# A change to a kernel

A Trainium2 kernel in Tile for eight cores. Each change is traced through the code before it is run; then its result is given, and at the end why.

## The inputs

From the reference program:

~~~python
kernel_name = 'mk_xattn_ffn_d2_seqx_r8_ca89b7'
~~~

The reference program's inputs, by name, type and shape, before any split over the cores:

~~~text
x: bfloat16 [64, 128, 128]
fside_BxSxS_0: bfloat16 [64, 128, 128]
ctx_1024: bfloat16 [64, 120, 128]
L0_xattn_Wq: bfloat16 [128, 128]
L0_xattn_bq: bfloat16 [128]
L0_xattn_Wk: bfloat16 [128, 128]
L0_xattn_bk: bfloat16 [128]
L0_xattn_Wv: bfloat16 [128, 128]
L0_xattn_bv: bfloat16 [128]
L0_xattn_Wp: bfloat16 [128, 128]
L0_xattn_bp: bfloat16 [128]
L0_ffn_wqkv: bfloat16 [24, 128]
L0_ffn_w1: bfloat16 [8, 704, 128]
L0_ffn_w2: bfloat16 [8, 128, 352]
L1_xattn_W_q: bfloat16 [128, 128]
L1_xattn_b_q: bfloat16 [128]
L1_xattn_W_k: bfloat16 [128, 128]
L1_xattn_b_k: bfloat16 [128]
L1_xattn_W_v: bfloat16 [128, 128]
L1_xattn_b_v: bfloat16 [128]
L1_xattn_W_o: bfloat16 [128, 128]
L1_xattn_b_o: bfloat16 [128]
L1_ffn_Wg: bfloat16 [8, 128]
L1_ffn_bg: bfloat16 [8]
L1_ffn_W1: bfloat16 [8, 64, 128]
L1_ffn_W2: bfloat16 [8, 128, 64]
~~~

## The kernel

This version passes the check below.

~~~python
from concourse import mybir
F32 = mybir.dt.float32
BF = mybir.dt.bfloat16
F16 = mybir.dt.float16
FR = mybir.dt.float32r
ACT = mybir.ActivationFunctionType
ALU = mybir.AluOpType
AX = mybir.AxisListType
EP = mybir.EngineType
NB = 8
S = 128
D = 128
SM = 120
H = 16
E0 = 8
F0 = 352
CAP = 64
SPIN = 368
EPS = 1e-5
SC = 8 ** -0.5
SHIFT = 6.0
FCH = [(0, 128), (128, 128), (224, 128)]
def input_shard_spec():
    b = (("core_a", "core_b", "hbm"), None, None)
    return {"x": b, "fside_BxSxS_0": b, "ctx_1024": b}
def kernel(tc, ins, outs):
    nc = tc.nc
    V, A, G, T, SY = nc.vector, nc.scalar, nc.gpsimd, nc.tensor, nc.sync
    out = outs[0]
    with (
        tc.sbuf_pool(name="cst", bufs=1) as cp,
        tc.sbuf_pool(name="wk", bufs=2) as wp,
        tc.psum_pool(name="pS", bufs=2) as pS,
        tc.psum_pool(name="pO", bufs=2) as pO,
        tc.psum_pool(name="pM", bufs=2) as pM,
    ):
        xin = [cp.tile([S, 4, D], BF, name="xin%d" % h) for h in range(2)]
        cxi = cp.tile([SM, NB, D], BF, name="cxi")
        wq = cp.tile([D, D], BF, name="wq")
        wk = cp.tile([D, D], BF, name="wk")
        wv = cp.tile([D, D], BF, name="wv")
        wpj = cp.tile([D, D], BF, name="wpj")
        brows = cp.tile([128, D], BF, name="brows")
        wrt = cp.tile([32, D], BF, name="wrt")
        fsT = cp.tile([D, NB, S], BF, name="fsT")
        cxT = cp.tile([D, NB, SM], BF, name="cxT")
        w1T = cp.tile([D, E0, 2 * F0], BF, name="w1T")
        w2T = cp.tile([128, 3, E0, D], BF, name="w2T")
        be = cp.tile([2, D], BF, name="be")
        warm1 = cp.tile([128, 1], F32, name="warm1")
        l1T = cp.tile([D, 4, D], BF, name="l1T")
        u1T = cp.tile([D, 4, 128], BF, name="u1T")
        u2T = cp.tile([128, 4, D], BF, name="u2T")
        junk = cp.tile([128, 512], BF, name="junk")
        V.memset(junk[:], 0.0)
        V.memset(brows[:], 0.0)
        V.memset(warm1[:], 0.0)
        A.activation(warm1[:], warm1[:], ACT.Exp)
        def row(eng, i, n, w=D, dst=brows):
            eng.dma_start(out=dst[i:i + 1, 0:w], in_=ins[n][:].rearrange("(o d) -> o d", o=1))
        def tload(dst, src):
            SY.dma_start_transpose(out=dst, in_=src)
        SY.dma_start(out=xin[0][:, 0, :], in_=ins["x"][0, :, :])
        SY.dma_start(out=xin[0][:, 1:4, :], in_=ins["x"][1:4, :, :].rearrange("b p d -> p b d"))
        A.dma_start(out=wk[:], in_=ins["L0_xattn_Wk"][:, :])
        A.dma_start(out=wq[:], in_=ins["L0_xattn_Wq"][:, :])
        row(A, 0, "L0_xattn_bq", dst=be)
        row(A, 1, "L0_xattn_bk", dst=be)
        tload(fsT[:].rearrange("d b q -> d (b q)"), ins["fside_BxSxS_0"][:, :, :].rearrange("b p d -> (b p) d"))
        A.dma_start(out=wv[:], in_=ins["L0_xattn_Wv"][:, :])
        tload(cxT[:].rearrange("d b q -> d (b q)"), ins["ctx_1024"][:, :, :].rearrange("b p d -> (b p) d"))
        SY.dma_start(out=cxi[:], in_=ins["ctx_1024"][:, :, :].rearrange("b p d -> p b d"))
        row(SY, 2, "L0_xattn_bv")
        SY.dma_start(out=wpj[:], in_=ins["L0_xattn_Wp"][:, :])
        row(SY, 3, "L0_xattn_bp")
        SY.dma_start(out=xin[1][:], in_=ins["x"][4:8, :, :].rearrange("b p d -> p b d"))
        SY.dma_start(out=wrt[0:24, :], in_=ins["L0_ffn_wqkv"][:, :])
        SY.dma_start(out=wrt[24:32, :], in_=ins["L1_ffn_Wg"][:, :])
        for i, n in ((4, "L1_xattn_b_q"), (5, "L1_xattn_b_k"), (6, "L1_xattn_b_v"), (7, "L1_xattn_b_o")):
            row(SY, i, n)
        row(SY, 8, "L1_ffn_bg", 8)
        for i, n in enumerate(["W_k", "W_v", "W_q", "W_o"]):
            tload(l1T[:, (1, 2, 0, 3)[i], :], ins["L1_xattn_" + n][:, :])
        tload(w1T[:].rearrange("d e f -> d (e f)"), ins["L0_ffn_w1"][:, :, :].rearrange("e f d -> (e f) d"))
        for c, (f0, fn) in enumerate(FCH):
            tload(w2T[:fn, c, :, :].rearrange("f e h -> f (e h)"), ins["L0_ffn_w2"][:, :, f0:f0 + fn].rearrange("e h f -> (e h) f"))
        tload(u1T[:].rearrange("d c r -> d (c r)"), ins["L1_ffn_W1"][:, :, :].rearrange("e r d -> (e r) d"))
        u2i = cp.tile([D, E0, 64], BF, name="u2i")
        SY.dma_start(out=u2i[:], in_=ins["L1_ffn_W2"][:, :, :].rearrange("e d r -> d e r"))
        ident = cp.tile([128, 128], BF, name="ident")
        identf = cp.tile([128, 128], F32, name="identf")
        mhalf = cp.tile([128, 4], F32, name="mhalf")
        G.memset(identf[:], 1.0)
        G.affine_select(out=identf[:], in_=identf[:], pattern=[[-1, 128]], compare_op=ALU.is_equal, fill=0.0, base=0, channel_multiplier=1)
        V.memset(mhalf[:], -0.5)
        hmg = cp.tile([128, 4, 4], F32, name="hmg")
        G.memset(hmg[:], 1.0)
        G.affine_select(out=hmg[:], in_=hmg[:], pattern=[[-8, 4], [-32, 4]], compare_op=ALU.is_ge, fill=0.0, base=0, channel_multiplier=1)
        G.affine_select(out=hmg[:], in_=hmg[:], pattern=[[8, 4], [32, 4]], compare_op=ALU.is_ge, fill=0.0, base=7, channel_multiplier=-1)
        V.tensor_copy(ident[:], identf[:])
        hm = cp.tile([128, 4], F32, name="hm")
        V.tensor_reduce(hm[:], hmg[:], axis=AX.X, op=ALU.add)
        vf = cp.tile([S, NB, H, 9], F16, name="vf")
        vc = cp.tile([SM, NB, H, 9], F16, name="vc")
        v1 = cp.tile([SM, NB, H, 9], BF, name="v1")
        wq32 = cp.tile([D, D], F32, name="wq32")
        wp32 = cp.tile([D, D], F32, name="wp32")
        V.tensor_copy(wq32[:], wq[:])
        warm = pS.tile([128, 2, 512], F32, name="S")
        def spin(n):
            for k in range(n):
                T.matmul(warm[:, k % 2, :], lhsT=junk[:, 0:128], rhs=junk[:], start=True, stop=True)
        def tpose(dst, srcs, evac=None, rows=128, cols=128, dt=BF):
            n = len(srcs)
            pt = pM.tile([128, n, 128], dt, name="M")
            idn = ident if dt == BF else identf
            for i, s in enumerate(srcs):
                p = s.shape[0]
                T.transpose(pt[:s.shape[1], i, :p], s, idn[:p, :p])
            (evac or V.tensor_copy)(dst, pt[:rows, :, :cols])
        def ln_norm(src, xn, i0, i1, pool=0):
            n = i1 - i0
            st = wp.tile([128, n, 6], F32, name="st%d" % n)
            mv = wp.tile([128, n, 2], F32, name="mv%d" % n)
            for i in range(n):
                V.bn_stats(st[:, i, :], src[:, i0 + i, :])
            for i in range(n):
                V.bn_aggr(mv[:, i, :], st[:, i, :])
            rs = wp.tile([128, n], F32, name="rs%d" % n)
            nm = wp.tile([128, n], F32, name="nm%d" % n)
            e = G if pool else V
            e.tensor_scalar(rs[:], mv[:, :, 1], EPS, None, op0=ALU.add)
            G.tensor_tensor(rs[:], rs[:], mhalf[:, :n], op=ALU.pow)
            if pool:
                G.tensor_tensor(nm[:], mv[:, :, 0], rs[:], op=ALU.mult)
                G.tensor_scalar(nm[:], nm[:], -1.0, None, op0=ALU.mult)
            else:
                V.scalar_tensor_tensor(nm[:], in0=mv[:, :, 0], scalar=-1.0, in1=rs[:], op0=ALU.mult, op1=ALU.mult)
            for i in range(n):
                e.tensor_scalar(xn[:, i0 + i, :], src[:, i0 + i, :], rs[:, i:i + 1], nm[:, i:i + 1], op0=ALU.mult, op1=ALU.add)
        def make_q(xnT, w, bi, dt, nm, i, pool=False):
            qp = pM.tile([128, 1, S], F32, name="M")
            T.matmul(qp[:, 0, :], lhsT=w, rhs=xnT[:, i, :], start=True, stop=True)
            qb = wp.tile([128, 4, S], dt, name="qb" + nm, tag="qb", bufs=5)
            mb = hm[:].rearrange("p (j o) -> p j o", o=1).to_broadcast([128, 4, S])
            if pool:
                qs = wp.tile([128, 1, S], F32, name="qs")
                V.tensor_scalar(qs[:], qp[:], bcol[:, bi:bi + 1], None, op0=ALU.add)
                G.tensor_tensor(qb[:], qs[:].to_broadcast([128, 4, S]), mb, op=ALU.mult)
            else:
                V.scalar_tensor_tensor(qb[:], in0=qp[:].to_broadcast([128, 4, S]), scalar=bcol[:, bi:bi + 1], in1=mb, op0=ALU.add, op1=ALU.mult)
            return qb
        def bias_mm(o, i, n, stop=False, start=False, rep=1):
            r = brows[:, :n] if rep == 1 else brows[:, :n].rearrange("p (o n) -> p o n", o=1).to_broadcast([128, rep, n])
            T.matmul(o, lhsT=ident[:, i:i + 1].to_broadcast([128, o.shape[0]]), rhs=r, start=start, stop=stop, skip_group_check=True)
        def v_proj(dst, xT, n, w, bi, hf):
            vp = pM.tile([128, 4, D], F32, name="M")
            bias_mm(vp[:n], bi, D, start=True, rep=4)
            for i in range(4):
                T.matmul(vp[:n, i, :], lhsT=xT[:, 4 * hf + i, :], rhs=w, start=False, stop=True, skip_group_check=True)
            V.tensor_copy(dst[:, 4 * hf:4 * hf + 4, :, 0:8], vp[:n].rearrange("p b (h e) -> p b h e", e=8))
        xr = [cp.tile([S, 4, D], F32, name="xr%d" % h) for h in range(2)]
        xo = [cp.tile([S, 2, D], BF, name="xo%d" % q) for q in range(4)]
        rds = [cp.tile([128, NB, H], F32, name="rd%d" % l) for l in range(2)]
        qbs, pts, ops, ob = {}, {}, {}, [None]
        def score(l, b, k):
            kT, kn, va = KT[l][k // 2]
            if k % 2 == 0:
                pts[l, b, k // 2] = wp.tile([128, H, S], BF if l else F16, name="P%d%d" % (k // 2, l), tag="P%d" % (k // 2))
            P, qb, gg = pts[l, b, k // 2], qbs[l, b], k % 2
            sp = pS.tile([128, 2, 512], F32, name="S")
            for g2 in range(2):
                g = 2 * gg + g2
                T.matmul(sp[:kn, g2, :], lhsT=kT[32 * g:32 * g + 32, b, :], rhs=qb[32 * g:32 * g + 32, :, :].rearrange("p j q -> p (j q)"), start=True, stop=True)
            A.activation(P[:kn, 8 * gg:8 * gg + 8, :].rearrange("p h q -> p (h q)"), sp[:kn, :, :].rearrange("p g n -> p (g n)"), ACT.Exp, scale=SC, bias=0.0 if l else -SHIFT)
        def pv(l, b, ti, h0, h1):
            if ti == 0 and h0 == 0 and l:
                ob[0] = pO.tile([128, 512], F32, name="O")
            if ti == 0 and h0 == 0:
                ops[l, b] = ob[0][:, 0:9 * H].rearrange("p (h e) -> p h e", e=9)
            kT, kn, va = KT[l][ti]
            for h in range(h0, h1):
                T.matmul(ops[l, b][:, h, :], lhsT=pts[l, b, ti][:kn, h, :], rhs=va[:kn, b, h, :], start=ti == 0 and h == 0, stop=ti == len(KT[l]) - 1, skip_group_check=True)
        def norm(l, b):
            op, rd = ops[l, b], rds[l][:, b, :]
            V.reciprocal(rd, op[:, :, 8])
            on = wp.tile([128, H, 8], BF if l else F32, name="on%d" % l)
            V.tensor_tensor(on[:], op[:, :, 0:8], rd.rearrange("p (h o) -> p h o", o=1).to_broadcast([128, H, 8]), op=ALU.mult)
            ops[l, b] = on
        def turn(l, b):
            dt = BF if l else F32
            oT = wp.tile([128, 1, 128], dt, name="oT%d" % l)
            tpose(oT[:], [ops[l, b][:].rearrange("p h e -> p (h e)")], dt=dt)
            ops[l, b] = oT
        def proj(l, b):
            hf, i = b // 4, b % 4
            res = xr[hf] if l else xin[hf]
            yp = pM.tile([128, D], F32, name="M")
            bias_mm(yp[:], 7 if l else 3, D, start=True)
            T.matmul(yp[:], lhsT=ops[l, b][:, 0, :], rhs=l1T[:, 3, :] if l else wp32[:], start=False, stop=True, skip_group_check=True)
            V.tensor_tensor(xr[hf][:, i, :], yp[:], res[:, i, :], op=ALU.add)
        def ln_pair(q, dt, pool=0):
            xn = wp.tile([128, 2, D], dt, name="xn" if dt == BF else "xnf")
            ln_norm(xr[q // 2][:, 2 * (q % 2):2 * (q % 2) + 2, :], xn, 0, 2, pool)
            return xn
        def turn_pair(xn, dt):
            xnT = wp.tile([D, 2, S], dt, name="xnT" if dt == BF else "xnTf")
            tpose(xnT[:], [xn[:, i, :] for i in range(2)], dt=dt)
            return xnT
        def top2(lg):
            m8 = wp.tile([128, 2, 8], F32, name="m8")
            for i in range(2):
                V.max(m8[:, i, :], lg[:, i, :])
            t = wp.tile([128, 2, 2], F32, name="gt2")
            V.tensor_tensor(t[:, :, 0], m8[:, :, 0], m8[:, :, 1], op=ALU.subtract)
            A.activation(t[:, :, 0], t[:, :, 0], ACT.Tanh, scale=0.5)
            V.tensor_scalar(t[:, :, 1], t[:, :, 0], -0.5, 0.5, op0=ALU.mult, op1=ALU.add)
            mk = wp.tile([128, 2, 8], BF, name="mk")
            V.tensor_tensor(mk[:], lg[:], m8[:, :, 1:2].to_broadcast([128, 2, 8]), op=ALU.is_ge)
            g = wp.tile([128, 2, 8], F32, name="g")
            V.tensor_tensor(g[:], lg[:], m8[:, :, 0:1].to_broadcast([128, 2, 8]), op=ALU.is_ge)
            V.tensor_tensor(g[:], g[:], t[:, :, 0:1].to_broadcast([128, 2, 8]), op=ALU.mult)
            V.tensor_tensor(g[:], g[:], t[:, :, 1:2].to_broadcast([128, 2, 8]), op=ALU.add)
            gb = wp.tile([128, 2, 8], BF, name="gb")
            V.tensor_tensor(gb[:], g[:], mk[:], op=ALU.mult)
            return mk, gb
        def router(xnT, tanh_exp):
            rp = pM.tile([128, 2, 24], F32, name="M")
            for i in range(2):
                T.matmul(rp[:, i, :], lhsT=xnT[:, i, :], rhs=wrT32[:], start=True, stop=True)
            r = wp.tile([128, 2, 24], F32, name="r")
            V.tensor_copy(r[:], rp[:])
            p = wp.tile([128, 2, 8, 8], F32, name="rp")
            V.tensor_tensor(p[:], r[:, :, 0:8].rearrange("p b (e o) -> p b e o", o=1).to_broadcast([128, 2, 8, 8]),
                            r[:, :, 8:16].rearrange("p b (o j) -> p b o j", o=1).to_broadcast([128, 2, 8, 8]), op=ALU.mult)
            m = wp.tile([128, 2, 8], F32, name="rm")
            V.tensor_reduce(m[:], p[:], axis=AX.X, op=ALU.max)
            V.tensor_tensor(p[:], p[:], m[:].rearrange("p b (e o) -> p b e o", o=1).to_broadcast([128, 2, 8, 8]), op=ALU.subtract)
            pf = p[:].rearrange("p b e j -> p (b e j)")
            if tanh_exp:
                A.activation(pf, pf, ACT.Tanh, scale=0.5)
                u = wp.tile([128, 128], F32, name="rq")
                V.tensor_scalar(u[:], pf, -1.0, 1.0, op0=ALU.mult, op1=ALU.add)
                V.reciprocal(u[:], u[:])
                V.scalar_tensor_tensor(pf, in0=pf, scalar=1.0, in1=u[:], op0=ALU.add, op1=ALU.mult)
            else:
                A.activation(pf, pf, ACT.Exp)
            z = wp.tile([128, 2, 8], F32, name="rs2")
            V.tensor_reduce(z[:], p[:], axis=AX.X, op=ALU.add)
            V.tensor_tensor(p[:], p[:], r[:, :, 16:24].rearrange("p b (o j) -> p b o j", o=1).to_broadcast([128, 2, 8, 8]), op=ALU.mult)
            n = wp.tile([128, 2, 8], F32, name="rn")
            V.tensor_reduce(n[:], p[:], axis=AX.X, op=ALU.add)
            V.reciprocal(z[:], z[:])
            V.tensor_tensor(n[:], n[:], z[:], op=ALU.mult)
            return top2(n)
        xgs, ogTs, hss = {}, {}, {}
        def dispatch(q, tanh_exp, pool, actcopy):
            hf, o, c = q // 2, 2 * (q % 2), {}
            if q % 2 == 0:
                xgs[hf] = wp.tile([D, E0, 4, CAP], BF, name="xg")
                ogTs[hf] = wp.tile([128, 4, 4, 128], BF, name="ogT")
            def d0():
                c["xn"] = ln_pair(q, F32, pool)
                c["xb"] = wp.tile([128, 2, D], BF, name="xb")
                G.tensor_copy(c["xb"][:], c["xn"][:])
            def d1():
                c["xnT"] = turn_pair(c["xn"], F32)
            def d2():
                c["mk"], c["gb"] = router(c["xnT"], tanh_exp)
            def d3():
                mk = c["mk"][:].rearrange("p b e -> p (b e)")
                rp = pM.tile([128, 16], F32, name="M")
                T.matmul(rp[:], lhsT=tri[:], rhs=mk, start=True, stop=True)
                rk = wp.tile([128, 16], BF, name="rk")
                V.scalar_tensor_tensor(rk[:], in0=mk, scalar=-256.0, in1=rp[:], op0=ALU.mult, op1=ALU.add)
                oh = c["oh"] = wp.tile([128, CAP, 16], BF, name="oh")
                V.tensor_tensor(oh[:], iot[:], rk[:].rearrange("p (o b) -> p o b", o=1).to_broadcast([128, CAP, 16]), op=ALU.is_equal)
                og = c["og"] = wp.tile([128, CAP, 16], BF, name="og")
                V.tensor_tensor(og[:], oh[:], c["gb"][:].rearrange("p b e -> p (b e)").rearrange("p (o b) -> p o b", o=1).to_broadcast([128, CAP, 16]), op=ALU.mult)
            def d4(i):
                gp = pM.tile([128, E0, CAP], F32, name="M")
                T.matmul(gp[:], lhsT=c["xb"][:, i, :], rhs=c["oh"][:, :, 8 * i:8 * i + 8].rearrange("p s e -> p e s"), start=True, stop=True)
                (A.copy if actcopy else V.tensor_copy)(xgs[hf][:, :, o + i, :], gp[:])
            def d5():
                pt = pM.tile([128, 2, 4, 128], BF, name="M")
                for i in range(2):
                    for pr in range(4):
                        for e2 in range(2):
                            T.transpose(pt[64 * e2:64 * e2 + 64, i, pr, :], c["og"][:, :, 8 * i + 2 * pr + e2], ident[:])
                (A.copy if actcopy else V.tensor_copy)(ogTs[hf][:, o:o + 2], pt[:])
            return [d0, d1, d2, d3, lambda: d4(0), lambda: d4(1), d5]
        hh, hps = {}, {}
        def ex_up(hf, st):
            pr, ci = divmod(st, 3)
            f0, fn = FCH[ci]
            xg = xgs[hf]
            sp = pS.tile([128, 2, 2, 256], F32, name="S")
            for ag in range(2):
                for e2 in range(2):
                    T.matmul(sp[:, ag, e2, :], lhsT=w1T[:, 2 * pr + e2, F0 * ag + f0:F0 * ag + f0 + fn], rhs=xg[:, 2 * pr + e2, :, :].rearrange("d b s -> d (b s)"), start=True, stop=True)
            sl = wp.tile([128, 512], BF, name="sl")
            A.activation(sl[:], sp[:, 0, :, :].rearrange("p e n -> p (e n)"), ACT.Silu)
            h = hh[hf, st] = wp.tile([128, 2, 4, CAP], BF, name="h")
            V.tensor_tensor(h[:].rearrange("p e b s -> p (e b s)"), sp[:, 1, :, :].rearrange("p e n -> p (e n)"), sl[:], op=ALU.mult)
        def ex_down(hf, st):
            pr, ci = divmod(st, 3)
            if st == 0:
                hss[hf] = wp.tile([128, 4, 4, D], BF, name="hs")
            if ci == 0:
                hps[hf] = pO.tile([128, 4, D], F32, name="O")
            hp, h = hps[hf], hh[hf, st]
            for b in range(4):
                for e2 in range(2):
                    T.matmul(hp[64 * e2:64 * e2 + 64, b, :], lhsT=h[:, e2, b, :], rhs=w2T[:, ci, 2 * pr + e2, :], start=(ci == 0 and b == 0), stop=ci == 2, skip_group_check=True)
            if ci == 2:
                (V.tensor_copy if pr % 2 else A.copy)(hss[hf][:, pr], hp[:])
        def ex_join(hf, bs=(0, 1, 2, 3)):
            n = len(bs)
            yp = pM.tile([128, n, D], F32, name="M")
            for b in bs:
                for pr in range(4):
                    T.matmul(yp[:, b - bs[0], :], lhsT=ogTs[hf][:, b, pr, :], rhs=hss[hf][:, pr, b, :], start=pr == 0, stop=pr == 3)
            V.tensor_tensor(xr[hf][:, bs[0]:bs[0] + n, :], yp[:], xr[hf][:, bs[0]:bs[0] + n, :], op=ALU.add)
        def ffn1(q):
            hf, o, c = q // 2, 2 * (q % 2), {}
            def f0():
                c["xn"] = ln_pair(q, BF)
            def f1():
                c["xnT"] = turn_pair(c["xn"], BF)
            def f2():
                rp = pM.tile([128, 2, 8], F32, name="M")
                for i in range(2):
                    T.matmul(rp[:, i, :], lhsT=c["xnT"][:, i, :], rhs=wrT[:, 0, 24:32], start=True, stop=False, skip_group_check=True)
                    bias_mm(rp[:, i, :], 8, 8, stop=True)
                lg = wp.tile([128, 2, 8], F32, name="lg")
                V.tensor_copy(lg[:], rp[:])
                _, c["gt"] = top2(lg)
            def f3(c2):
                sp = c["sp", c2] = pS.tile([128, 2, 2, 256], F32, name="S")
                for k in range(2):
                    T.matmul(sp[:, 0, k, :], lhsT=u1T[:, 2 * c2 + k, :], rhs=c["xnT"][:].rearrange("d b q -> d (b q)"), start=True, stop=True)
                sl = c["sl", c2] = wp.tile([128, 512], BF, name="sl")
                A.activation(sl[:], sp[:, 0, :, :].rearrange("p k n -> p (k n)"), ACT.Gelu)
            def f4(c2):
                sp = c["sp", c2]
                for k in range(2):
                    for i in range(2):
                        for e2 in range(2):
                            e = 2 * (2 * c2 + k) + e2
                            T.matmul(sp[64 * e2:64 * e2 + 64, 1, k, 128 * i:128 * i + 128], lhsT=c["gt"][:, i, e:e + 1].to_broadcast([128, 64]), rhs=ident[:], start=True, stop=True)
                h = c["h", c2] = wp.tile([128, 2, 256], BF, name="h1", tag="h")
                V.tensor_tensor(h[:].rearrange("p k n -> p (k n)"), sp[:, 1, :, :].rearrange("p k n -> p (k n)"), c["sl", c2][:], op=ALU.mult)
            def f5(c2):
                if c2 == 0:
                    c["acc"] = pO.tile([128, 2, D], F32, name="O")
                for k in range(2):
                    for i in range(2):
                        T.matmul(c["acc"][:, i, :], lhsT=c["h", c2][:, k, 128 * i:128 * i + 128], rhs=u2T[:, 2 * c2 + k, :], start=(c2 == 0 and k == 0 and i == 0), stop=(c2 == 1 and k == 1), skip_group_check=True)
            def f6():
                V.tensor_tensor(xo[q][:], c["acc"][:], xr[hf][:, o:o + 2, :], op=ALU.add)
            return dict(f0=f0, f1=f1, f2=f2, f3=f3, f4=f4, f5=f5, f6=f6)
        bcol = cp.tile([128, 32], F32, name="bcol")
        kfT = cp.tile([D, NB, S], FR, name="kfT")
        cxR = cp.tile([D, NB, SM], FR, name="cxR")
        def k_proj(hf):
            kp = pM.tile([128, 512], F32, name="M")
            T.matmul(kp[:], lhsT=wk[:], rhs=fsT[:, 4 * hf:4 * hf + 4, :].rearrange("d b q -> d (b q)"), start=True, stop=True)
            A.activation(kfT[:, 4 * hf:4 * hf + 4, :].rearrange("d b q -> d (b q)"), kp[:], ACT.Identity, bias=bcol[:, 1:2])
        xnA = wp.tile([128, 4, D], F32, name="xnf")
        xnTA = wp.tile([D, 4, S], F32, name="xnTf")
        with tc.manual_schedule(engines={EP.PE, EP.Pool}):
            spin(17)
            ln_norm(xin[0], xnA, 0, 1)
            ln_norm(xin[0], xnA, 1, 4)
            tpose(xnTA[:, 0:1, :], [xnA[:, 0, :]], dt=F32)
            pt = pM.tile([128, 2], BF, name="M")
            T.transpose(pt[:, :], be[:], ident[:2, :2])
            V.tensor_copy(bcol[:, 0:2], pt[:, 0:2])
            spin(3)
            qbs[0, 0] = make_q(xnTA, wq32[:], 0, FR, "0", 0)
            spin(2)
            k_proj(0)
            spin(3)
        A.copy(cxR[:, 0:4], cxT[:, 0:4])
        for t, n in ((vf, S), (vc, SM), (v1, SM)):
            V.memset(t[:n, :, :, 8:9], 1.0)
        for h in range(2):
            G.tensor_copy(vc[:, 4 * h:4 * h + 4, :, 0:8], cxi[:, 4 * h:4 * h + 4, :].rearrange("p b (h e) -> p b h e", e=8))
            if h == 0:
                G.tensor_copy(wp32[:], wpj[:])
        G.tensor_copy(cxR[:, 4:8], cxT[:, 4:8])
        tri = cp.tile([128, 128], BF, name="tri")
        G.memset(tri[:], 1.0)
        G.affine_select(out=tri[:], in_=tri[:], pattern=[[1, 128]], compare_op=ALU.is_gt, fill=0.0, base=0, channel_multiplier=-1)
        iot_i = cp.tile([128, CAP], mybir.dt.int32, name="iot_i")
        G.iota(iot_i[:], pattern=[[1, CAP]], base=-256, channel_multiplier=0)
        iot = cp.tile([128, CAP, 16], BF, name="iot")
        G.tensor_copy(iot[:], iot_i[:].rearrange("p (s o) -> p s o", o=1).to_broadcast([128, CAP, 16]))
        wrT = cp.tile([D, 1, 32], BF, name="wrT")
        wrT32 = cp.tile([D, 24], F32, name="wrT32")
        k1T = cp.tile([D, NB, SM], BF, name="k1T")
        def k1_proj(hf):
            kp = pM.tile([128, 4 * SM], F32, name="M")
            T.matmul(kp[:], lhsT=l1T[:, 1, :], rhs=cxT[:, 4 * hf:4 * hf + 4, :].rearrange("d b q -> d (b q)"), start=True, stop=True)
            V.tensor_scalar(k1T[:, 4 * hf:4 * hf + 4, :].rearrange("d b q -> d (b q)"), kp[:], bcol[:, 5:6], None, op0=ALU.add)
        def small():
            pt = pM.tile([128, 128], BF, name="M")
            T.transpose(pt[:, :], brows[:], ident[:])
            V.tensor_copy(bcol[:, 2:16], pt[:, 2:16])
            tpose(wrT[:], [wrt[:]], cols=32)
            V.tensor_copy(wrT32[:], wrT[:, 0, 0:24])
        def u2_turn():
            tpose(u2T[:], [u2i[:, 2 * c:2 * c + 2, :].rearrange("d e r -> d (e r)") for c in range(4)], evac=lambda o, i: V.tensor_scalar(o, i, 2.0, None, op0=ALU.mult))
        KT = [[(cxR, SM, vc), (kfT, S, vf)], [(k1T, SM, v1)]]
        xnB = wp.tile([128, 4, D], F32, name="xnf4", tag="xnf4")
        xnTB = wp.tile([D, 4, S], F32, name="xnTf4", tag="xnTf4")
        todo = {}
        def at(t, *fs):
            todo.setdefault(t, []).extend(fs)
        def set_q(l, b, xT, w, bi, dt, nm, i, pool):
            def f():
                qbs[l, b] = make_q(xT, w, bi, dt, nm, i, pool)
            return f
        def run(t):
            for f in todo.pop(t, ()):
                f()
        at(0, lambda: tpose(xnTA[:, 1:4, :], [xnA[:, i, :] for i in range(1, 4)], dt=F32))
        for b in range(1, 4):
            at((1, 3, 5)[b - 1], set_q(0, b, xnTA, wq32[:], 0, FR, "0", b, b > 1))
        at(2, lambda: v_proj(vf, fsT, S, wv[:], 2, 0))
        at(5, lambda: k_proj(1))
        at(8, lambda: ln_norm(xin[1], xnB, 0, 4, 4))
        at(10, lambda: tpose(xnTB[:], [xnB[:, i, :] for i in range(4)], dt=F32))
        at(9, lambda: v_proj(vf, fsT, S, wv[:], 2, 1))
        at(12, small)
        for i in range(4):
            at(13 + 3 * i, set_q(0, 4 + i, xnTB, wq32[:], 0, FR, "0", i, True))
        at(14, lambda: k1_proj(0))
        at(15, lambda: v_proj(v1, cxT, SM, l1T[:, 2, :], 6, 0))
        at(17, lambda: k1_proj(1))
        at(18, lambda: v_proj(v1, cxT, SM, l1T[:, 2, :], 6, 1))
        at(20, u2_turn)
        at(21, lambda: G.memset(w2T[0:32, 2, :, :], 0.0))
        for b in range(8):
            t = 4 * b
            at(t + 3, lambda b=b: pv(0, b, 0, 0, 16))
            at(t + 4, lambda b=b: pv(0, b, 1, 0, 8))
            at(t + 5, lambda b=b: (pv(0, b, 1, 8, 16), norm(0, b)))
            at(t + 7, lambda b=b: turn(0, b))
            at(t + 8, lambda b=b: proj(0, b))
        ds = [dispatch(q, q >= 2, 1, q >= 2) for q in range(4)]
        for q, sl in ((0, (12, 15, 16, 22, 24, 25, 26)), (1, (20, 23, 24, 29, 31, 31, 33)), (2, (28, 31, 32, 37, 39, 39, 40)), (3, (36, 39, 40, 45, 47, 47, 48))):
            for k, t in enumerate(sl):
                at(t, ds[q][k])
        with tc.manual_schedule(engines={EP.PE}):
            for t in range(32):
                score(0, t // 4, t % 4)
                run(t)
                if t % 4 == 2:
                    ob[0] = pO.tile([128, 512], F32, name="O")
                if t > 1:
                    T.matmul(ob[0][:, 512 - SPIN:], lhsT=junk[:, 0:128], rhs=junk[:, 0:SPIN], start=t % 4 == 2, stop=True, skip_group_check=True)
            for t in range(12):
                ex_up(0, t)
                if t:
                    ex_down(0, t - 1)
                run(32 + t)
            ex_down(0, 11)
            run(44)
            def l1_q(q):
                c = {}
                def a():
                    c["xn"] = ln_pair(q, BF)
                def d():
                    c["xnT"] = turn_pair(c["xn"], BF)
                def e(i):
                    qbs[1, 2 * q + i] = make_q(c["xnT"], l1T[:, 0, :], 4, BF, "1", i)
                return [a, d, lambda: e(0), lambda: e(1)]
            la, lb, lc, ld = [l1_q(q) for q in range(4)]
            run(45)
            ex_join(0, (0, 1))
            run(46)
            ex_join(0, (2, 3))
            run(47)
            for t, f in ((0, la[0]), (1, lb[0]), (4, la[1]), (6, la[2]), (7, la[3]), (8, lb[1]), (9, lb[2]), (10, lb[3])):
                at(t + 48, f)
            for t in range(12):
                ex_up(1, t)
                if t:
                    ex_down(1, t - 1)
                run(48 + t)
            ex_down(1, 11)
            score(1, 0, 0)
            ex_join(1, (0, 1))
            score(1, 0, 1)
            ex_join(1, (2, 3))
            F = [ffn1(q) for q in range(4)]
            for b in range(8):
                t = 2 * b
                at(t + 103, lambda b=b: (pv(1, b, 0, 0, 16), norm(1, b)))
                at(t + 105, lambda b=b: turn(1, b))
                at(t + 106, lambda b=b: proj(1, b))
            for t, f in ((2, lc[0]), (3, ld[0]), (4, lc[1]), (5, lc[2]), (6, lc[3]), (6, ld[1]), (7, ld[2]), (8, ld[3])):
                at(t + 100, f)
            for q, sl in ((0, (9, 12, 13)), (1, (13, 16, 17)), (2, (17, 20, 21)), (3, (21, 23, 24))):
                at(100 + sl[0], F[q]["f0"])
                at(100 + sl[1], F[q]["f1"])
                at(100 + sl[2], F[q]["f2"])
            for t in range(2, 16):
                score(1, t // 2, t % 2)
                run(100 + t)
            every = [cp.tile([128, 8, 2 * D], BF, name="every%d" % q) for q in range(4)]
            ov = out[:, :, :].rearrange("(r h b) p d -> h r p b d", r=8, h=4)
            def send(q):
                with tc.collective(replica_groups=[list(range(8))], shared_outs=[every[q][:]], sems=1) as cc:
                    (recv,) = cc.sems
                    inc = cc.remote_dma_broadcast_einops(every[q][:], xo[q][:].rearrange("p b d -> p (b d)"), remote_sem=recv, repeat="R p f -> S p R f")
                    cc.wait_inc(recv, inc, acquire=[every[q][:]])
                for r in range(8):
                    SY.dma_start(out=ov[q, r], in_=every[q][:, r, :].rearrange("p (b d) -> p b d", d=D))
            def fin(q):
                f = F[q]
                return [lambda: f["f3"](0), lambda: f["f3"](1), lambda: f["f4"](0), lambda: f["f4"](1), lambda: f["f5"](0), lambda: (f["f5"](1), f["f6"](), send(q))]
            a0, a1, a2, a3 = [fin(q) for q in range(4)]
            run(116)
            a0[0](), a0[1]()
            run(117)
            a0[2](), a0[3]()
            run(118)
            a1[0](), a0[4](), a1[1](), a0[5]()
            run(119), run(120)
            a1[2](), a1[3](), a1[4]()
            run(121)
            a1[5](), a2[0](), a2[1]()
            run(122), run(123)
            a2[2](), a2[3](), a2[4]()
            run(124)
            a2[5](), a3[0](), a3[1]()
            a3[2](), a3[3](), a3[4](), a3[5]()
~~~

## The check

Each version is built for the chip and then run in the instruction-level simulator with its race detector on. The run must end, and the outputs must be finite and agree with the reference within bounds. A version can fail by a data race, a semaphore race, a deadlock, NaN or inf, wrong values, a read of memory that it has not written, or a refusal by the build. The simulator fills memory that was never written with NaN and refuses most reads of bytes that still belong to an earlier tile. Tile gives a tile its slot at its first write; tiles of one tag take their slots in the order in which the code first writes them, while other ready work may be reordered; a deadlock over slots is found when the kernel is built.

## Change 1, to the kernel above

~~~diff
--- before.py
+++ after.py
@@ -145,7 +145,10 @@
             mb = hm[:].rearrange("p (j o) -> p j o", o=1).to_broadcast([128, 4, S])
             if pool:
                 qs = wp.tile([128, 1, S], F32, name="qs")
-                V.tensor_scalar(qs[:], qp[:], bcol[:, bi:bi + 1], None, op0=ALU.add)
+                if nm == "1":
+                    A.activation(qs[:], qp[:], ACT.Identity, bias=bcol[:, bi:bi + 1])
+                else:
+                    V.tensor_scalar(qs[:], qp[:], bcol[:, bi:bi + 1], None, op0=ALU.add)
                 G.tensor_tensor(qb[:], qs[:].to_broadcast([128, 4, S]), mb, op=ALU.mult)
             else:
                 V.scalar_tensor_tensor(qb[:], in0=qp[:].to_broadcast([128, 4, S]), scalar=bcol[:, bi:bi + 1], in1=mb, op0=ALU.add, op1=ALU.mult)
@@ -300,8 +303,14 @@
                     T.matmul(sp[:, ag, e2, :], lhsT=w1T[:, 2 * pr + e2, F0 * ag + f0:F0 * ag + f0 + fn], rhs=xg[:, 2 * pr + e2, :, :].rearrange("d b s -> d (b s)"), start=True, stop=True)
             sl = wp.tile([128, 512], BF, name="sl")
             A.activation(sl[:], sp[:, 0, :, :].rearrange("p e n -> p (e n)"), ACT.Silu)
-            h = hh[hf, st] = wp.tile([128, 2, 4, CAP], BF, name="h")
-            V.tensor_tensor(h[:].rearrange("p e b s -> p (e b s)"), sp[:, 1, :, :].rearrange("p e n -> p (e n)"), sl[:], op=ALU.mult)
+            h = hh[hf, st] = wp.tile([128, 2, 4, CAP], BF, name="h", bufs=3)
+            hv, gv = h[:].rearrange("p e b s -> p (e b s)"), sp[:, 1, :, :].rearrange("p e n -> p (e n)")
+            if ci == 1:
+                gs = wp.tile([128, 512], BF, name="gs")
+                A.copy(gs[:], gv)
+                G.tensor_tensor(hv, gs[:], sl[:], op=ALU.mult)
+            else:
+                V.tensor_tensor(hv, gv, sl[:], op=ALU.mult)
         def ex_down(hf, st):
             pr, ci = divmod(st, 3)
             if st == 0:
@@ -313,7 +322,7 @@
                 for e2 in range(2):
                     T.matmul(hp[64 * e2:64 * e2 + 64, b, :], lhsT=h[:, e2, b, :], rhs=w2T[:, ci, 2 * pr + e2, :], start=(ci == 0 and b == 0), stop=ci == 2, skip_group_check=True)
             if ci == 2:
-                (V.tensor_copy if pr % 2 else A.copy)(hss[hf][:, pr], hp[:])
+                A.copy(hss[hf][:, pr], hp[:])
         def ex_join(hf, bs=(0, 1, 2, 3)):
             n = len(bs)
             yp = pM.tile([128, n, D], F32, name="M")
@@ -325,6 +334,8 @@
             hf, o, c = q // 2, 2 * (q % 2), {}
             def f0():
                 c["xn"] = ln_pair(q, BF)
+                c["xrr"] = wp.tile([128, 2, D], FR, name="xrr")
+                A.copy(c["xrr"][:], xr[hf][:, o:o + 2, :])
             def f1():
                 c["xnT"] = turn_pair(c["xn"], BF)
             def f2():
@@ -353,11 +364,14 @@
             def f5(c2):
                 if c2 == 0:
                     c["acc"] = pO.tile([128, 2, D], F32, name="O")
+                    for t in range(2):
+                        for i in range(2):
+                            T.matmul(c["acc"][:, t, :], lhsT=sel[:, i, t, :], rhs=c["xrr"][:, i, :], start=t == 0 and i == 0, stop=False, skip_group_check=True)
                 for k in range(2):
-                    for i in range(2):
-                        T.matmul(c["acc"][:, i, :], lhsT=c["h", c2][:, k, 128 * i:128 * i + 128], rhs=u2T[:, 2 * c2 + k, :], start=(c2 == 0 and k == 0 and i == 0), stop=(c2 == 1 and k == 1), skip_group_check=True)
+                    for t in range(2):
+                        T.matmul(c["acc"][:, t, :], lhsT=c["h", c2][:, k, :].rearrange("p (n t) -> p t n", t=2)[:, t, :], rhs=u2T[:, 2 * c2 + k, :], start=False, stop=(c2 == 1 and k == 1), skip_group_check=True)
             def f6():
-                V.tensor_tensor(xo[q][:], c["acc"][:], xr[hf][:, o:o + 2, :], op=ALU.add)
+                A.copy(xo[q][:], c["acc"][:])
             return dict(f0=f0, f1=f1, f2=f2, f3=f3, f4=f4, f5=f5, f6=f6)
         bcol = cp.tile([128, 32], F32, name="bcol")
         kfT = cp.tile([D, NB, S], FR, name="kfT")
@@ -392,6 +406,8 @@
         tri = cp.tile([128, 128], BF, name="tri")
         G.memset(tri[:], 1.0)
         G.affine_select(out=tri[:], in_=tri[:], pattern=[[1, 128]], compare_op=ALU.is_gt, fill=0.0, base=0, channel_multiplier=-1)
+        self_ = cp.tile([128, 2, 2, 128], F32, name="self_")
+        sel = cp.tile([128, 2, 2, 128], FR, name="sel")
         iot_i = cp.tile([128, CAP], mybir.dt.int32, name="iot_i")
         G.iota(iot_i[:], pattern=[[1, CAP]], base=-256, channel_multiplier=0)
         iot = cp.tile([128, CAP, 16], BF, name="iot")
@@ -441,6 +457,11 @@
         at(18, lambda: v_proj(v1, cxT, SM, l1T[:, 2, :], 6, 1))
         at(20, u2_turn)
         at(21, lambda: G.memset(w2T[0:32, 2, :, :], 0.0))
+        def make_sel():
+            G.memset(self_[:], 1.0)
+            G.affine_select(out=self_[:], in_=self_[:], pattern=[[128, 2], [-1, 2], [-2, 128]], compare_op=ALU.is_equal, fill=0.0, base=0, channel_multiplier=1)
+            G.tensor_copy(sel[:], self_[:])
+        at(46, make_sel)
         for b in range(8):
             t = 4 * b
             at(t + 3, lambda b=b: pv(0, b, 0, 0, 16))
@@ -448,18 +469,18 @@
             at(t + 5, lambda b=b: (pv(0, b, 1, 8, 16), norm(0, b)))
             at(t + 7, lambda b=b: turn(0, b))
             at(t + 8, lambda b=b: proj(0, b))
-        ds = [dispatch(q, q >= 2, 1, q >= 2) for q in range(4)]
+        ds = [dispatch(q, q >= 2, 1, q >= 1) for q in range(4)]
         for q, sl in ((0, (12, 15, 16, 22, 24, 25, 26)), (1, (20, 23, 24, 29, 31, 31, 33)), (2, (28, 31, 32, 37, 39, 39, 40)), (3, (36, 39, 40, 45, 47, 47, 48))):
             for k, t in enumerate(sl):
                 at(t, ds[q][k])
         with tc.manual_schedule(engines={EP.PE}):
             for t in range(32):
                 score(0, t // 4, t % 4)
-                run(t)
                 if t % 4 == 2:
                     ob[0] = pO.tile([128, 512], F32, name="O")
                 if t > 1:
                     T.matmul(ob[0][:, 512 - SPIN:], lhsT=junk[:, 0:128], rhs=junk[:, 0:SPIN], start=t % 4 == 2, stop=True, skip_group_check=True)
+                run(t)
             for t in range(12):
                 ex_up(0, t)
                 if t:
@@ -474,7 +495,7 @@
                 def d():
                     c["xnT"] = turn_pair(c["xn"], BF)
                 def e(i):
-                    qbs[1, 2 * q + i] = make_q(c["xnT"], l1T[:, 0, :], 4, BF, "1", i)
+                    qbs[1, 2 * q + i] = make_q(c["xnT"], l1T[:, 0, :], 4, BF, "1", i, q < 2)
                 return [a, d, lambda: e(0), lambda: e(1)]
             la, lb, lc, ld = [l1_q(q) for q in range(4)]
             run(45)
@@ -510,14 +531,14 @@
                 score(1, t // 2, t % 2)
                 run(100 + t)
             every = [cp.tile([128, 8, 2 * D], BF, name="every%d" % q) for q in range(4)]
-            ov = out[:, :, :].rearrange("(r h b) p d -> h r p b d", r=8, h=4)
+            ov = out[:, :, :].rearrange("(r q b) p d -> q r (b p d)", r=8, q=4)
             def send(q):
                 with tc.collective(replica_groups=[list(range(8))], shared_outs=[every[q][:]], sems=1) as cc:
                     (recv,) = cc.sems
                     inc = cc.remote_dma_broadcast_einops(every[q][:], xo[q][:].rearrange("p b d -> p (b d)"), remote_sem=recv, repeat="R p f -> S p R f")
                     cc.wait_inc(recv, inc, acquire=[every[q][:]])
-                for r in range(8):
-                    SY.dma_start(out=ov[q, r], in_=every[q][:, r, :].rearrange("p (b d) -> p b d", d=D))
+                for r in range(0, 8, 4):
+                    SY.dma_start(out=ov[q, r:r + 4].rearrange("r (p x) -> p r x", p=128), in_=every[q][:, r:r + 4, :])
             def fin(q):
                 f = F[q]
                 return [lambda: f["f3"](0), lambda: f["f3"](1), lambda: f["f4"](0), lambda: f["f4"](1), lambda: f["f5"](0), lambda: (f["f5"](1), f["f6"](), send(q))]
~~~

### Trace

**Step 1, the hunks in order.**
- `make_q`: for `nm == "1"` with `pool`, `qs` is written by an ACT Identity with bias.
- `ex_up`: tag `h` gets `bufs=3`. At `ci == 1` ACT copies `gv` to a new tag `gs` and Pool multiplies.
- `ex_down`: every evacuation of `hp` is on ACT.
- `f0`: new tag `xrr`, FR, [128,2,128].
- `f5`: four `sel` matmuls open `acc`, and the `h` weights are taken with stride 2.
- `f6`: ACT copies `acc` to `xo[q]`.
- New constants `self_` and `sel`, filled by `make_sel` at tick 46.
- `ds`: `actcopy` also for q = 1.
- Layer-0 loop: `run(t)` moves behind the filler matmul on `ob[0]`.
- `l1_q`: pool path for q < 2.
- `ov` and the store: two DMAs of four ranks each, flat token order.

**Step 2, `make_q`.** Can Pool meet a PSUM operand? `A.activation(qs[:], qp[:], ACT.Identity, bias=bcol[:, bi:bi + 1])` takes PSUM to SBUF, and `G.tensor_tensor(qb[:], qs[:]...` reads only SBUF tiles `qs` and `hm`. `bcol[:, 4:5]` is filled by `small` at tick 12, and the first layer-1 query comes at tick 54. For q = 2, 3 the argument is False and the old branch runs. Nothing goes astray here.

**Step 3, `ex_up`.** At st = 0 (pr 0, ci 0) DVE multiplies as before. At st = 1, `A.copy(gs[:], gv)` takes 512 values from the second bank of `sp`, and Pool multiplies `gs` by `sl`, both BF in SBUF, into `h`. At st = 11 (ci 2) it is DVE again. `gs` is written at st 1, 4, 7, 10, each with its Pool reader in the same call. The shape is 2·4·64 = 512 on all sides.

Does the third slot of `h` cause trouble with `name="h1", tag="h"` in `f4`, which names no `bufs`? How the builder treats two counts for one tag is not printed. If 2 slots or 3 result, is there a hang? The PE order is up(t), down(t-1), so at most two `h` live. In the tail, `a0[2], a0[3]` write two, `a0[4], a0[5]` read them at 118, and `a1[2], a1[3]` write at 120. Two are enough, so either count is live. A refusal over the mismatch stays an unseen possibility.

**Step 4, `ex_down`.** `A.copy(hss[hf][:, pr], hp[:])` reads one PSUM bank (4·128 fp32) into BF SBUF. `hps` rotates over the two `O` slots; the tile for pr 2 waits for the copy of pr 0, which depends on earlier PE work only. This is an engine change and no more.

**Step 5, the `xrr` tile and slots.** The writes are at f0 ticks 109, 113, 117, 121. `proj(1, 1)` is at 2+106 = 108 and `proj(1, 7)` at 14+106 = 120, so each pair of `xr` is final before its f0. With two slots, q = 2 (tick 117) needs the slot of q = 0, read by `a0[4]` at 118, later in the code. Could that hang? ACT is not in `engines={EP.PE}`, so other ready ACT work, such as the Gelu that `a0[4]` depends on, may go first. The PE work between 117 and `a0[4]` never uses q = 2's `xrr`. q = 3 at 121 waits on `a1[4]`, issued at 120. No cycle arises.

**Step 6, `sel` values.** The affine value is p + 128·i − t − 2·n, kept at 1 where zero. So `sel[p,i,t,n]` is 1 when token 128i+p equals 2n+t. For n = 0, t = 1: p = 1, i = 0. For n = 64, t = 0: p = 0, i = 1. For n = 127, t = 1: p = 127, i = 1. Summing over i gives residual token 2n+t at row n. Each is written by `G.memset`, `affine_select`, then `G.tensor_copy(sel[:], self_[:])`, in `run(46)`, which is called; the first read is at tick 118. Both matmul operands are FR and were written as FR by an engine, as `cxR` and `qb` are.

**Step 7, the accumulation in `acc`.** [128,2,128] fp32 is 1 KiB, one bank. The order is sel(t0,i0) start, sel(t0,i1), sel(t1,i0), sel(t1,i1), then eight `h` matmuls without start. The Trainium skill's PSUM page says the opening matmul clears the bits of the whole bank and later ones overwrite clear columns and add to set ones. Thus t1,i0 overwrites columns 128–255 and t1,i1 adds. No second start occurs, so no partial sum is lost.

The weights: `h` columns are token 128i+q, and `rearrange("p (n t) -> p t n", t=2)[:, t, :]` gives column 2n+t, 128 columns with step 2. Row n, half t matches step 6. c2 and k still sum over four expert pairs.

**Step 8, `f6` and the store.** `xo[q][n, t, :]` now holds token 2n+t. `ov` splits 64 batches as r 8, q 4, b 2, flat index (b·128+p)·128+d; cut as `(p x)` with p = 128, x is 256, so row n holds tokens 2n and 2n+1. `every[q][n, r, :]` has the same 256 values. r runs 0 and 4, covering eight ranks; both sides are [128,4,256]. The queue's read still stands behind `cc.wait_inc(recv, inc, acquire=[every[q][:]])`. The permutation cancels.

**Step 9, the moved `run(t)`.** Does the filler spoil a PV group? `ob[0]` is replaced at t = 2, 6, …, 30; PV for b runs at 4b+3, 4b+4, 4b+5. For b = 0: the filler at 2 starts the bank on columns 144–511; at 3 the filler adds zeros, then PV head 0 starts and clears bits, and heads 1–15 overwrite; at 4 the filler goes to 144 onward, then PV adds in columns 0–143; at 5 likewise, then `norm`. The next starting filler, at 6, has a new tile.

Does any function at 4b+2 use the old `ob[0]`? `turn` is at 4b+7, `proj` at 4b+8, and `ops` was captured at 4b+3. For b = 7 the tile from 30 is captured at 31 and finished at 32 and 33, where no filler runs. The filler at 4b+2 reuses a slot whose `norm` came at 4b−3. No wait points forward.

**Step 10, dispatch and space.** `actcopy` for q = 1 only moves PSUM copies to ACT. Space: the new bytes are `self_` and `sel` 4 KiB, `xrr` 2, `gs` 2, `h` 1, about 9 KiB. The constants come to roughly 82 KB and the work pool to about 97 KB, together below 208 KiB. PSUM pools are untouched at eight banks.

**Step 11, weighing.** The riskiest new access is the reordered residual in `acc`. It is closed by the agreement of `pattern=[[128, 2], [-1, 2], [-2, 128]]`, the strided `h` and the `(p x)` store. The only thing left open is the differing `bufs` on tag `h`. The forecast is a pass.

Verdict before the run: it passes the check (chance of passing: 85 in 100).

### Result

The version was refused by the build.

~~~text
AssertionError: In a pool, same tags must have the same bufs, align_bytes and offset, but bufs 2 != 3 or align_bytes 32 != 32 or offset None != None for h
~~~

## Trying a fix

Step 3 of the trace already found this fault and left it open: `ex_up` now asks for `bufs=3` on `h`, while `f4` writes `tag="h"` with the pool's 2, as the message's `bufs 2 != 3 ... for h` states. The `h1` tile must state 3 as well.

~~~diff
--- before.py
+++ after.py
@@ -360,5 +360,5 @@
                             e = 2 * (2 * c2 + k) + e2
                             T.matmul(sp[64 * e2:64 * e2 + 64, 1, k, 128 * i:128 * i + 128], lhsT=c["gt"][:, i, e:e + 1].to_broadcast([128, 64]), rhs=ident[:], start=True, stop=True)
-                h = c["h", c2] = wp.tile([128, 2, 256], BF, name="h1", tag="h")
+                h = c["h", c2] = wp.tile([128, 2, 256], BF, name="h1", tag="h", bufs=3)
                 V.tensor_tensor(h[:].rearrange("p k n -> p (k n)"), sp[:, 1, :, :].rearrange("p k n -> p (k n)"), c["sl", c2][:], op=ALU.mult)
             def f5(c2):
~~~

Both allocations under tag `h` now state three slots, and both shapes hold 512 BF elements, so the assertion is satisfied. The tag `qb` names its count at its only call. The third slot costs 1 KiB per partition, already in step 10's total. A later fault hidden by the build refusal, such as in the strided FR residual, the space total or the moved fillers, remains possible but looks unlikely. Chance of passing: 82 in 100.

The patched version passed the check.

The patched version passed, so the build accepts three slots under `h` and the simulator found no further fault in the run; it was not run on a chip. The patch cures the fault, adds no order and gives up no part of the change. The code shows no other place to mend. No run tested alone the `sel` residual, the moved `run(t)` or the flat store, so none is proven by itself.

## Why change 1 failed

The rule comes from the builder's assertion: within a pool, tiles of one tag must agree in slot count, alignment and offset. A tile that names no count takes the pool's, here 2 from `tc.sbuf_pool(name="wk", bufs=2)`. Before the change neither user of the tag named a count, so both had the pool's.

On a chip. The build refuses this version, so no program exists and nothing reaches a chip.

The trace in hindsight. Step 3 is the one that went wrong. It saw that the `f4` tile names no `bufs` and asked whether 2 or 3 slots would result. It then tested only whether either count could hang, and set the refusal aside as "an unseen possibility". The assumption was that the builder quietly settles on one count. Nothing in the passing kernel showed that it accepts two counts for one tag: the only count written on a tile there, `bufs=5` for tag `qb`, stands in a single `wp.tile` call that serves both layers.

Step 11 named the differing `bufs` as the only thing left open and still forecast a pass. The slot count in step 3, at most two `h` tiles live, does not bear on the refusal. The patched version keeps the permutation of steps 6 to 8 and passes, so that reasoning is not contradicted.

To carry over. When a change gives `bufs=` to one tile, search the pool for every other tile of that tag, including those that join by `tag=` under another name, and compare the counts, taking the pool's default where none is written; this builder refuses unequal ones, and unequal `align_bytes` or `offset` within a tag as well.
